# A change to a kernel

A Trainium2 kernel in raw Bass. Each change is traced through the code before it is run; then its result is given, and at the end why.

## The inputs

From the reference program:

~~~python
kernel_name = 'mk_decoder_preln_d4_seqx_r4_610c40'
~~~

The reference program's inputs, by name, type and shape:

~~~text
x: float32 [8, 256, 256]
ctx_1024: float32 [8, 256, 256]
mask_Bx1xSxS2_ik0: int32 [8, 1, 256, 256]
mask_Bx1xS2_ik0: int32 [8, 1, 256]
mask_BxS2_bk1: bool [8, 256]
L0_attn_in_proj_w: float32 [4864, 256]
L0_attn_in_proj_b: float32 [4864]
L0_attn_conv_w: float32 [2304, 4]
L0_attn_dt_bias: float32 [32]
L0_attn_A_log: float32 [32]
L0_attn_L: float32 [32, 15]
L0_attn_D: float32 [32]
L0_attn_norm_w: float32 [2048]
L0_attn_out_proj_w: float32 [256, 2048]
L0_attn_out_proj_b: float32 [256]
L0_xattn_Wq: float32 [256, 256]
L0_xattn_bq: float32 [256]
L0_xattn_Wk: float32 [256, 256]
L0_xattn_bk: float32 [256]
L0_xattn_Wv: float32 [256, 256]
L0_xattn_bv: float32 [256]
L0_xattn_Wo: float32 [256, 256]
L0_xattn_bo: float32 [256]
L0_ffn_gate_w: float32 [8, 256]
L0_ffn_gate_b: float32 [8]
L0_ffn_w1: float32 [8, 256, 256]
L0_ffn_b1: float32 [8, 256]
L0_ffn_w3: float32 [8, 256, 256]
L0_ffn_b3: float32 [8, 256]
L0_ffn_w2: float32 [8, 256, 256]
L0_ffn_b2: float32 [8, 256]
L0_ffn_ws1: float32 [512, 256]
L0_ffn_bs1: float32 [512]
L0_ffn_ws3: float32 [512, 256]
L0_ffn_bs3: float32 [512]
L0_ffn_ws2: float32 [256, 512]
L0_ffn_bs2: float32 [256]
L1_attn_Wq: float32 [256, 256]
L1_attn_Wk: float32 [256, 256]
L1_attn_Wv: float32 [256, 256]
L1_attn_Wo: float32 [256, 256]
L1_attn_bo: float32 [256]
L1_attn_w: float32 [16]
L1_attn_v: float32 [16]
L1_xattn_Wv: float32 [256, 256]
L1_xattn_Wk: float32 [256, 256]
L1_xattn_Wq: float32 [256, 256]
L1_xattn_Wo: float32 [256, 256]
L1_xattn_bo: float32 [256]
L1_ffn_w_gate: float32 [768, 256]
L1_ffn_w_up: float32 [768, 256]
L1_ffn_w_down: float32 [256, 768]
L2_attn_A: float32 [64]
L2_attn_B: float32 [64, 256]
L2_attn_C: float32 [256, 64]
L2_attn_D: float32 [256]
L2_attn_log_dt: float32 [256]
L2_ffn_switch_w: float32 [256, 8]
L2_ffn_switch_b: float32 [8]
L2_ffn_w1: float32 [8, 256, 1024]
L2_ffn_b1: float32 [8, 1024]
L2_ffn_w2: float32 [8, 1024, 256]
L2_ffn_b2: float32 [8, 256]
L3_attn_Wq: float32 [256, 256]
L3_attn_bq: float32 [256]
L3_attn_Wk: float32 [256, 256]
L3_attn_bk: float32 [256]
L3_attn_Wv: float32 [256, 256]
L3_attn_bv: float32 [256]
L3_attn_gamma: float32 [256]
L3_attn_beta: float32 [256]
L3_xattn_Wq: float32 [256, 512]
L3_xattn_Wkv: float32 [256, 1024]
L3_xattn_Wo: float32 [512, 256]
L3_xattn_ln_x_g: float32 [256]
L3_xattn_ln_x_b: float32 [256]
L3_xattn_ln_l_g: float32 [256]
L3_xattn_ln_l_b: float32 [256]
L3_xattn_ln_o_g: float32 [256]
L3_xattn_ln_o_b: float32 [256]
L3_ffn_gate_w: float32 [8, 256]
L3_ffn_we_gate: float32 [8, 256, 256]
L3_ffn_we_up: float32 [8, 256, 256]
L3_ffn_we_down: float32 [8, 256, 256]
L3_ffn_ws_gate: float32 [512, 256]
L3_ffn_ws_up: float32 [512, 256]
L3_ffn_ws_down: float32 [256, 512]
~~~

## The kernel

This version passes the check below. Parts that the changes do not touch are left out, as marked.

~~~python
from contextlib import ExitStack
import math
import numpy as np
import concourse.bass as bass
from concourse import mybir
P = 128
B, T, D = 8, 256, 256
N = B * T
NT = N // P
KD = D // P
TB = T // P
BLK = 512
NBLK = N // BLK
F32 = mybir.dt.float32
I32 = mybir.dt.int32
# ... lines 16 to 21 left out
ROWS = 8
# ... lines 23 to 39 left out
        self.filled, self.emptied, self.bufs = sig(name + "_filled"), sig(name + "_emptied"), bufs
# ... lines 41 to 52 left out
    def empty(self, ins):
        ins.then_inc(self.emptied, 1)
# ... lines 55 to 57 left out
    def link(self, ins):
        self.n += 1
        ins.then_inc(self.sem, 1)
        self.eng.wait_ge(self.sem, self.n)
class Core:
    def __init__(self, nc, ctx, dram):
        self.nc, self.dram = nc, dram
        sb = lambda name, shape, dt=F32: ctx.enter_context(nc.sbuf_tensor(name, shape, dt))
# ... lines 66 to 69 left out
        self.ident = sb("ident", [P, P])
# ... lines 71 to 77 left out
        self.banks = [ctx.enter_context(nc.psum_tensor(f"bank{i}", [P, BLK], F32)) for i in range(8)]
# ... lines 79 to 81 left out
        nc, sig = self.nc, Signals(self.nc, tag)
# ... lines 83 to 98 left out
    sig = Signals(nc, tag)
# ... lines 100 to 119 left out
    sig = Signals(nc, tag)
    with ExitStack() as stack:
        sb = c.tiles(stack, tag)
        stats = sb("stats", [P, NT, 6])
        mv = sb("mv", [P, NT, 2])
        rstd = sb("rstd", [P, NT, 3])
# ... lines 126 to 194 left out
def routed(c, tag, top, F, gated, biases, renorm=False, capacity=None, shared=0, context=None):
    nc, w = c.nc, c.dram
    R, M, KINDS, SM = 8, F // P, 1 + gated, shared // P
# ... lines 198 to 202 left out
    with ExitStack() as stack:
        sb = c.tiles(stack, tag)
        xn = sb("xn", [P, top, NT, W1])
        row_ids, spare_ids = sb("row_ids", [P, top, NT]), sb("spare_ids", [P, S])
        stats, mv, rstd = sb("stats", [P, NT, 6]), sb("mv", [P, NT, 2]), sb("rstd", [P, NT, 3])
        gate, gate_b = sb("gate", [P, KD, R]), sb("gate_b", [P, R])
        iota, less64 = sb("iota", [P, S]), sb("less64", [P, R])
        tri, tri16 = sb("tri", [P, 2, P]), sb("tri16", [P, 2, P], BF16)
        ones = sb("ones", [P, R])
        prob, tmp, spot = sb("prob", [P, NT, R]), sb("tmp", [P, NT, R]), sb("spot", [P, NT, R])
        onehot = [sb(f"onehot{k}", [P, NT, R]) for k in range(top)]
        taken = sb("taken", [P, NT + 1, R], BF16)
        best, wsum = sb("best", [P, top, NT]), sb("wsum", [P, NT])
        n_tiles, upto, before = sb("n_tiles", [P, R]), sb("upto", [P, R]), sb("before", [P, R])
# ... lines 217 to 248 left out
        sig = Signals(nc, tag)
# ... lines 250 to 254 left out
        EARLY, MID, LATE = ([0, 1], [2], [3]) if shared else ([], [], [])
        FIRST = len(EARLY) * SM * KINDS
# ... lines 257 to 647 left out
                    v.tensor_copy(taken[:, 0:NT, :], onehot[0][:]).then_inc(sig("taken"), 1)
                else:
                    v.tensor_tensor(taken[:, 0:NT, :], onehot[0][:], onehot[1][:], ALU.add).then_inc(sig("taken"), 1)
# ... lines 651 to 765 left out
def softmax_attention(c, tag, H, rows, MQ, KT, DV, kind, scale, norm=None):
    nc, w = c.nc, c.dram
    NK, C = KT * P, H * DV
# ... lines 769 to 772 left out
    KC = C // P
    G = P // (rows * twins)
# ... lines 775 to 780 left out
    W = sum(nk for _, _, nk in items[0][1])
    PER_ROW = n // G
    LA, NP, NPT, NSB, RLAG = (2, 12, 8, 8, 4) if twins == 2 else (2, 6, 4, 4, 3)
    total, steps = ROWS * n, ROWS * n // G
# ... lines 785 to 799 left out
        sb = c.tiles(stack, tag)
# ... lines 801 to 810 left out
        bias = [sb(f"bias{i}", [P, TB if kind == "pairs" else 1, NK]) for i in range(2)]
# ... lines 812 to 895 left out
        sig = Signals(nc, tag)
# ... lines 897 to 1145 left out
                            vec.tensor_scalar(b_[:], m_[:], 0.0, -1e20 * scale, ALU.is_equal, ALU.mult).then_inc(sig("bias"), 1)
# ... lines 1147 to 1150 left out
                            vec.tensor_scalar(b_[:, :, 0:T], b_[:, :, 0:T], 3e38, None, ALU.mult).then_inc(sig("bias"), 1)
# ... lines 1152 to 1191 left out
                    def reciprocal(g):
                        r, i = divmod(g, n)
                        dve.wait_ge(sig("exp"), S * (g + 1))
                        rs = rsum[r % 2][:, i, :]
                        vec.reciprocal(rs, rs).then_inc(sig("reciprocal"), 1)
# ... lines 1197 to 1278 left out
        sb = c.tiles(stack, "L2x")
        xb, cb, v = ([sb(f"{n}{i}", [P, TB, D]) for i in range(k)] for n, k in (("xb", 3), ("cb", 2), ("v", 3)))
        mask = [sb(f"mask{i}", [P, T], I32) for i in range(2)]
        bias = [sb(f"bias{i}", [P, T]) for i in range(2)]
# ... lines 1283 to 1285 left out
        sig = Signals(nc, "L2x")
# ... lines 1287 to 1367 left out
                            vec.tensor_scalar(bias[r % 2][:], mask[r % 2][:], -1e9, None, ALU.mult).then_inc(sig("bias"), 1)
# ... lines 1369 to 1387 left out
        sb = c.tiles(stack, "L3xn")
# ... lines 1389 to 1392 left out
def layer1_ffn(c):
    nc, w = c.nc, c.dram
    I = 768
    MI = I // P
# ... lines 1397 to 1401 left out
    with ExitStack() as stack:
        sb = c.tiles(stack, "L1f")
# ... lines 1404 to 1415 left out
        def scale_of(ch, vec, t, factor=None):
# ... lines 1417 to 1428 left out
        def clip(ch, vec, a, low=True):
# ... lines 1430 to 1432 left out
        sig = Signals(nc, "L1f")
        with nc.Block() as block:
# ... lines 1435 to 1437 left out
            def pieces(n):
                outer, inner = (MI, KD) if n != "down" else (KD, MI)
# ... lines 1440 to 1630 left out
def layer2_attn(c):
    nc, w = c.nc, c.dram
    L, S = 64, 64
# ... lines 1634 to 1637 left out
    with ExitStack() as stack:
        sb = c.tiles(stack, "L2a")
# ... lines 1640 to 1642 left out
        with ExitStack() as inner:
# ... lines 1644 to 1646 left out
            power, ones = sw("power", [P, L]), sw("ones", [P, P])
# ... lines 1648 to 1699 left out
        sig = Signals(nc, "L2a")
        with nc.Block() as block:
# ... lines 1702 to 1732 left out
            def _(dve):
# ... lines 1734 to 1742 left out
                def join(k):
# ... lines 1744 to 1746 left out
                    for q in range(2):
                        rows = slice(4 * q, 4 * q + 4)
# ... lines 1749 to 1751 left out
                    for q in range(2):
                        rows = slice(4 * q, 4 * q + 4)
# ... lines 1754 to 1769 left out
def layer3_attn(c):
    nc, w = c.nc, c.dram
    H, DH = 16, 16
    SHIFT = 0.21
    with ExitStack() as stack:
        sb = c.tiles(stack, "L3a")
# ... lines 1776 to 1779 left out
        ones, diag = sb("ones", [P, P]), sb("blockdiag", [P, P])
# ... lines 1781 to 1790 left out
        sig = Signals(nc, "L3a")
        with nc.Block() as block:
            qk_banks, v_bank, sum_bank, turned_bank, kv_bank, out_bank = c.banks[0:2], c.banks[2], c.banks[3], c.banks[4], c.banks[5], c.banks[6]
            @block.tensor
            def _(pe):
# ... lines 1796 to 1822 left out
                def gather(r):
                    qk, rot, v = qk_r[r % 2], rot_r[r % 2], v_r[r % 2]
# ... lines 1825 to 1877 left out
            def _(dve):
                ch = Chain(dve, sig("dve_chain"))
                vec = nc.vector
                def rotate(r):
                    qk, rot, tmp = qk_r[r % 2], rot_r[r % 2], tmp_r[r % 2]
# ... lines 1883 to 1892 left out
                def normaliser(r):
                    qk, tmp, z = qk_r[r % 2], tmp_r[r % 2], z_r[r % 2]
# ... lines 1895 to 1907 left out
                def residual(r):
                    res, z, stats, mv, rstd = res_r[r % 2], z_r[r % 2], stats_r[r % 2], mv_r[r % 2], rstd_r[r % 2]
# ... lines 1910 to 1922 left out
                def finish(r):
                    res, mv, rstd = res_r[r % 2], mv_r[r % 2], rstd_r[r % 2]
# ... lines 1925 to 1946 left out
def layer0_xattn(c):
    nc, w = c.nc, c.dram
    H, DH, G = 16, 16, 4
    STEPS = H // G
    with ExitStack() as stack:
        sb = c.tiles(stack, "L0x")
# ... lines 1953 to 1956 left out
        ones, twin = sb("ones", [P, P]), sb("twin", [P, 2])
# ... lines 1958 to 1964 left out
        att = [sb(f"att{i}", [P, 3 * P]) for i in range(2 * G)]
# ... lines 1966 to 1971 left out
        sig = Signals(nc, "L0x_z")
# ... lines 1973 to 1983 left out
        sig = Signals(nc, "L0x")
        with nc.Fori(0, B // ROWS) as turn:
            with nc.Block() as block:
# ... lines 1987 to 1993 left out
                def _(pe):
# ... lines 1995 to 2009 left out
                    def prefix(r):
                        pe.wait_ge(sig("k"), r + 1)
                        bank = d_ring.claim(pe)
                        tri, k_ = causal[:, 0:P], k[r % 2]
# ... lines 2014 to 2105 left out
                def _(pool):
                    tt = nc.gpsimd.tensor_tensor
                    def keys(r):
# ... lines 2109 to 2118 left out
                def _(dve):
# ... lines 2120 to 2128 left out
                    def keys(r):
# ... lines 2130 to 2132 left out
                    def divide(r):
                        dve.wait_ge(sig("inverse"), KD * (r + 1))
                        dve.wait_ge(sig("weighted"), STEPS * (r + 1))
                        for t in range(TB):
                            ts = slice(t * P, (t + 1) * P)
# ... lines 2138 to 2148 left out
                    def add(r):
# ... lines 2150 to 2153 left out
                        dve.wait_ge(d_ring.emptied, d_ring.n_out)
# ... lines 2155 to 2183 left out
def layer0_attn(c):
    nc, w = c.nc, c.dram
    H, HD, DI, KC = 32, 64, 2048, 4
    MH = H * 16 // P
    MX = 18
    NPX, NPH = MX // 2, H // 2
# ... lines 2190 to 2209 stand in the diff
            keys.append(("SS", rho - 2, 0))
        if a % GRP == 2 and 0 <= s - 6 and s - 6 < PAIRS:
            keys.append(("O", (s - 6) // GRP, 0))
        if a % GRP == 3 and 0 <= s + 1 < PAIRS:
            keys.append(("E", s + 1, 0))
            keys += [("Z", s + 1, 0), ("Z", s + 3, 0)]
        return keys
    steps = range(FIRST, LAST)
# ... lines 2218 to 2222 left out
    with ExitStack() as stack:
        sb = c.tiles(stack, "L0a")
        wd = sb("wd", [P, 2, KD, MH * P])
        wout = sb("wout", [P, DI // P, D])
        norm = sb("norm", [P, DI // P])
        bz, bx, bd = sb("bz", [P, DI // P]), sb("bx", [P, MX]), sb("bd", [P, 2, MH])
        conv = sb("conv", [P, MX, KC])
# ... lines 2230 to 2243 stand in the diff
        xc = [sb(f"xc{i}", [P, 2, KC - 1 + T]) for i in range(3)]
        xf = [sb(f"xf{i}", [P, 2, T]) for i in range(4)]
        bc = sb("bc", [P, 2, T])
        pre, sp = sb("pre", [P, 2, MH, T]), sb("sp", [P, 2, MH, T])
        gcT = sb("gcT", [P, MH, T])
# ... lines 2249 to 2255 stand in the diff
        ex = [sb(f"ex{i}", [P, 2, T]) for i in range(3)]
        xs = [sb(f"xs{i}", [P, TB, T]) for i in range(2)]
# ... lines 2258 to 2261 left out
        ss = sb("ss", [P, TB, 4])
        stats, mv, rstd = sb("stats", [P, NT, 6]), sb("mv", [P, NT, 2]), sb("rstd", [P, NT, 3])
        normed = lambda n, j: xs[j // 2][:, j % 2, :] if n == 3 else (yzT if n == 1 else zT)[:, j, :]
        sig = Signals(nc, "L0a")
        with nc.Block() as block:
            rv = Ring(sig, "rv", c.banks[0:2])
# ... lines 2268 to 2272 left out
            def taken(eng, key):
                eng.wait_ge(emptied_by(key), n_emptied[key])
# ... lines 2275 to 2278 left out
            def _(sync):
                sync.dma_start(c.x[:, 0:4, :], c.dram["x"][:, 0:4, :]).then_inc(sig("x_first"), 16)
                for s in steps:
                    for what, rho, n in items_at(s):
                        if what == "X":
                            q = chunk(rho, n)
                            if q >= 3:
                                sync.wait_ge(sig("misc"), index[("X", *divmod(q - 3, NPX))] + 1)
                            sync.dma_start(wx[q % 3][:], w["L0a_wx"][:, :, n * 2 * P:(n + 1) * 2 * P]).then_inc(sig(f"wx{q % 3}"), 16)
# ... lines 2288 to 2294 stand in the diff
                            sync.dma_start(to, come_from).then_inc(sig("late_consts"), 16)
                    if s == FIRST + 9:
                        sync.dma_start(wout[:], w["L0a_wout"]).then_inc(sig("wout"), 16)
                    if s % GRP == 3 and 0 <= s + 1 < PAIRS:
# ... lines 2299 to 2302 left out
                        sync.dma_start(wz[b % 2][:], w["L0a_wz"][:, :, i * P:(i + GRP) * P]).then_inc(sig(f"wz{b % 2}"), 16)
                sync.wait_ge(sig("valued"), PAIRS - NPH)
# ... lines 2305 to 2307 left out
            def _(pe):
# ... lines 2309 to 2316 left out
                def turn_x(n, k):
                    bank = claim(("N", n, k))
                    if n == 0 and k == 0:
                        pe.wait_ge(sig("ident"), 16)
                    pe.wait_ge(sig("normed"), n + 1)
                    for j in range(4):
                        last = tp(bank[:, j * P:(j + 1) * P], normed(n, j)[:, k * P:(k + 1) * P], c.ident[:])
# ... lines 2324 to 2331 stand in the diff
                            last = mm(bank[:, j * T:(j + 1) * T], wx[q % 3][:, k, j * P:(j + 1) * P], x(k), start=(k == 0), stop=(k == KD - 1))
                    last.then_inc(sig("misc"), 1)
# ... lines 2334 to 2339 stand in the diff
                        for k in range(KD):
                            last = mm(bank[:, j * T:(j + 1) * T], wd[:, i, k, (m + j) * P:(m + j + 1) * P], x(k), start=(k == 0), stop=(k == KD - 1))
# ... lines 2342 to 2349 left out
                def inner(rho, _):
# ... lines 2351 to 2354 left out
                def turn_rows(what, rho, t):
                    bank = claim((what, rho, t))
                    pe.wait_ge(sig("direct" if what == "TU" else "offset"), rho + 1)
# ... lines 2358 to 2369 left out
                def output(q, _):
                    bank = claim(("O", q, 0))
                    pe.wait_ge(sig("yz"), GRP * (q + 1))
                    if q == 0:
                        pe.wait_ge(sig("wout_scaled"), 1)
# ... lines 2375 to 2380 left out
                def squares(r, _):
                    bank = claim(("SS", r, 0))
                    pe.wait_ge(sig("summed"), (NPH // 2 - 1) * (r + 1))
# ... lines 2384 to 2387 left out
                def picks(g):
                    r, i = divmod(g, NPH)
                    if i == 0:
                        pe.wait_ge(sig("R"), r + 1)
                    two = [None, None]
                    for j in range(2):
                        for d in range(2):
                            if j == 0:
                                two[d] = rv.claim(pe)
                            h = 2 * (i + d) + j
                            rows = slice(h % 8 // 2 * 32, h % 8 // 2 * 32 + 32)
                            last = mm(two[d][:, j * T:(j + 1) * T], pick[rows, j, :], R[r % 2][rows, h // 8, :], start=True, stop=True)
# ... lines 2400 to 2406 stand in the diff
                    bank, (r, i) = claim(("E", g, 0)), divmod(g, NPH)
                    pe.wait_ge(sig("far_scales"), 2 * (r + 1))
                    for d in range(GRP):
                        last = mm(bank[:, d * P:(d + 1) * P], pick8[:, d, :], R8[r % 2][:, i // GRP, :], start=True, stop=True)
# ... lines 2411 to 2417 left out
                def values(g):
# ... lines 2419 to 2424 left out
                    pe.wait_ge(sig("att"), g + 1)
# ... lines 2426 to 2428 left out
                    for t in range(TB):
                        ts = slice(t * P, (t + 1) * P)
# ... lines 2431 to 2436 left out
                for s in steps:
# ... lines 2438 to 2441 left out
                    if s == -2:
                        pe.wait_ge(sig("late_consts"), 16 * len(late_consts))
# ... lines 2444 to 2451 left out
            def _(act):
                a = nc.scalar.activation
                def empty(ins, key):
                    ins.then_inc(emptied_by(key), 1)
# ... lines 2456 to 2473 left out
                def far_scales(rho):
                    act.wait_ge(sig("nb"), rho + 1)
                    a(R8[rho % 2][:], R8[rho % 2][:], ACT.Exp).then_inc(sig("far_scales"), 1)
                    a(source_w[rho % 2][:], nb[rho % 2][:, 0, :], ACT.Exp).then_inc(sig("far_scales"), 1)
                def decays(rho, n):
                    key = ("D", rho, n)
                    bank = turned_out(act, key)
                    if n == 0 and rho:
                        act.wait_ge(sig("R"), rho)
# ... lines 2483 to 2487 left out
                    for j in range(2):
                        last = a(pre[:, i, m + j, :], bank[:, j * T:(j + 1) * T], ACT.Identity, bias=bd[:, i, m + j:m + j + 1],
                                 scale=lcol[:, m + j:m + j + 1] if i == 0 else 1.0)
                    empty(last, key)
                def take_x_turned(n, k):
                    key = ("N", n, k)
                    bank = turned_out(act, key)
# ... lines 2495 to 2501 stand in the diff
                    if q >= 3:
# ... lines 2503 to 2506 left out
                def first_tap(rho, p):
# ... lines 2508 to 2515 left out
                    for j in range(2):
                        a(xf[q % 4][:, j, :], xc[q % 3][:, j, 0:T], ACT.Copy, scale=conv[:, 2 * p + j, 0:1]).then_inc(sig("tap"), 1)
                def silu(rho, p):
# ... lines 2519 to 2522 left out
                    a((bc if p == 0 else xf[q % 4])[:], xf[q % 4][:], ACT.Silu).then_inc(sig("silu"), 1)
                def take_x(rho, p):
                    key = ("XT", rho, p)
                    bank = turned_out(act, key)
                    if p == 1 and rho >= 2:
                        act.wait_ge(sig("valued"), NPH * (rho - 1))
                    empty(a(xt[rho % 2][:, :, (p - 1) * T:p * T], bank[:].rearrange("p (t e) -> p t e", t=TB), ACT.Copy), key)
# ... lines 2530 to 2538 left out
                def square(g):
                    r, k = g // NPH, g % NPH // 2
                    act.wait_ge(sig("yz"), g + 2)
                    if k == 0 and r:
                        turned_out(act, ("SS", r - 1, 0))
                    n = (NPH // 2 - 1) * r + k
                    if k and n >= 3:
# ... lines 2546 to 2551 stand in the diff
                spreads(1, slice(0, 4))
                act.wait_ge(sig("first_consts"), 16 * len(first_consts))
                act.wait_ge(sig("pads"), 3)
                for s in steps:
                    rho, at = s // NPH + 1, s % NPH
# ... lines 2557 to 2571 stand in the diff
                                decays(rho, n)
# ... lines 2573 to 2615 stand in the diff
                def add_squares(g):
                    r, k = g // NPH, g % NPH // 2
                    pool.wait_ge(sig("squared"), g // 2 + 1)
                    if k:
                        n = (NPH // 2 - 1) * r + k
# ... lines 2621 to 2632 stand in the diff
            def _(dve):
# ... lines 2634 to 2636 left out
                def empty(ins, key):
                    ins.then_inc(emptied_by(key), 1)
                by_head = lambda a: a.rearrange("p t (h d) -> p t h d", d=HD)
                def variance(ts):
# ... lines 2641 to 2643 left out
                    for t in ts:
                        last = vec.bn_aggr(mv[:, t, :], stats[:, t, :])
# ... lines 2646 to 2655 stand in the diff
                        last = vec.tensor_scalar(normed(n, j), c.x[:, t, :], mv[:, t, 0:1], rstd[:, t, 2:3], ALU.subtract, ALU.mult)
                    last.then_inc(sig("normed"), 1)
                def values(n):
# ... lines 2659 to 2666 left out
                    vec.tensor_tensor(by_head(xs[n % 2][:]), by_head(xt[r % 2][:, :, (p - 1) * T:p * T]),
                       coef[r % 2][:, :, hs].unsqueeze(3).to_broadcast([P, TB, 4, HD]), ALU.mult).then_inc(sig("xs"), 1)
                    if p == 1:
                        dve.wait_ge(sig("far_scales"), 2 * (r + 1))
                    vec.tensor_tensor(xw[n % 2][:].rearrange("p (h d) -> p h d", d=HD), by_head(xt[r % 2][:, :, (p - 1) * T:p * T])[:, 0],
                       source_w[r % 2][:, hs].unsqueeze(2).to_broadcast([P, 4, HD]), ALU.mult).then_inc(sig("xw"), 1)
# ... lines 2673 to 2675 left out
                    empty(vec.tensor_tensor(far[g // 2 % 2][:], bank, rise[g // GRP % 2][:, g % GRP:g % GRP + 2, :], ALU.mult), ("F", g, 0))
# ... lines 2677 to 2687 left out
                def masked_rows(g):
# ... lines 2689 to 2704 stand in the diff
                    dve.wait_ge(sig("valued"), g + 1)
                    taken(dve, ("Z", g - g % 2, 0))
# ... lines 2707 to 2709 left out
                    taken(dve, ("F", g - g % 2, 0))
                    ch.link(vec.tensor_tensor(y_bank[:, P:T], y_bank[:, P:T], far[g // 2 % 2][:, g % 2, :], ALU.add))
# ... lines 2712 to 2752 stand in the diff
                    for t in range(TB):
                        key = ("TU", rho, t)
                        bank = turned_out(dve, key)
                        empty(vec.tensor_scalar(coef[rho % 2][:, t, :], heads(bank), qdiag[:, t:t + 1], None, ALU.mult), key)
                    taken(dve, ("TU", rho, TB - 1))
# ... lines 2758 to 2766 stand in the diff
                def biases(rho):
                    for t in range(TB):
                        key = ("TN", rho, t)
# ... lines 2770 to 2772 left out
                    vec.sem_inc(sig("nb"), 1)
# ... lines 2774 to 2778 left out
                def mean_square(r):
                    key = ("SS", r, 0)
                    bank = turned_out(dve, key)
                    empty(vec.tensor_scalar(ss[:, :, 1], bank[:, 0:TB], 1.0 / DI, 1e-5, ALU.mult, ALU.add), key)
                    taken(dve, key)
# ... lines 2784 to 2790 stand in the diff
                    xr = c.x[:, r * TB:(r + 1) * TB, :]
# ... lines 2792 to 2801 stand in the diff
                vec.tensor_tensor(bd[:, 1, :], bd[:, 1, :], dtb[:], ALU.add).then_inc(sig("bd"), 1)
                for s in steps:
                    rho, at = s // NPH + 1, s % NPH
# ... lines 2805 to 2808 left out
                    if 0 <= s < PAIRS:
                        attend(s)
                    if s % 2 == 0 and 0 <= s < PAIRS:
# ... lines 2812 to 2855 stand in the diff
def pack(inputs):
    i = {k: np.asarray(v) for k, v in inputs.items()}
    a = {}
    def rows(w):
# ... lines 2860 to 2974 left out
        sig = Signals(nc, "last")
# ... lines 2976 to 2993 left out
~~~

## The check

Each version is built for the chip and then run in the instruction-level simulator with its race detector on. The run must end, and the outputs must be finite and agree with the reference within bounds. A version can fail by a data race, a semaphore race, a deadlock, NaN or inf, wrong values, a read of memory that it has not written, or a refusal by the build. The simulator fills memory that was never written with NaN and refuses most reads of bytes that still belong to an earlier tile. The race detector takes semaphore waits and drains, with what follows from them, as order. Queue order serves between TensorE's matmuls and transposes, except in the row-tile case below; on another engine it does not order a compute instruction's write after an earlier compute instruction's read, whatever the distance. It also counts as data races, when nothing orders them, two engines on one PSUM bank and 32-partition quadrant, reads included; two matmuls from different row tiles of one tiling mode into one bank and quadrant; and two Pool instructions in which different Q7 cores both read or both write the same 16 partitions, the cores being counted from each operand's start partition. A wait on an engine's compute instruction covers its earlier compute instructions. Most reads of SBUF or PSUM bytes last written under another tensor's name are refused, padding included.

## Change 1, to the kernel above

~~~diff
--- before.py
+++ after.py
@@ -2190,20 +2190,22 @@
     PAIRS = B * NPH
     GRP = 4
     NZ, NY = 7, 6
-    A_AT = {0: [("X", 0), ("X", 1)], 1: [("D", 0)], 2: [("D", 1), ("D", 2)], 3: [("D", 3), ("X", 2)], 4: [("XT", 1), ("QK", 0)],
-            6: [("TU", 0), ("TU", 1)], 7: [("X", 3)], 8: [("X", 4), ("XT", 2), ("TN", 0), ("TN", 1)], 9: [("X", 5)], 10: [("X", 6)],
-            12: [("X", 7), ("XT", 3), ("XT", 4), ("XT", 5)], 13: [("X", 8)]}
-    CONV_AT = {0: 0, 1: 1, 3: 2, 7: 3, 8: 4, 9: 5, 10: 6, 12: 7, 13: 8}
-    SILU_AT = {3: (0, 1), 7: (2,), 11: (3, 4, 5), 15: (6, 7, 8)}
+    A_AT = {0: [("D", 0), ("D", 1)], 1: [("D", 2), ("D", 3)], 4: [("X", 0), ("X", 1)], 5: [("X", 2)], 8: [("X", 3), ("X", 4)],
+            9: [("X", 5), ("QK", 0), ("XT", 1), ("XT", 2)], 10: [("TU", 0), ("TU", 1)], 12: [("X", 6), ("X", 7), ("TN", 0), ("TN", 1)],
+            13: [("X", 8), ("XT", 3), ("XT", 4), ("XT", 5)]}
+    CONV_AT = {4: 0, 5: 1, 6: 2, 8: 3, 9: 4, 10: 5, 12: 6, 13: 7, 14: 8}
+    SILU_AT = {7: (0, 1, 2), 11: (3, 4, 5), 15: (6, 7, 8)}
     BLOCK_AT = {13: (1, 2), 14: (3,)}
     FIRST, LAST = -NPH, PAIRS + 6
     def items_at(s):
         rho, a = s // NPH + 1, s % NPH
-        keys = [("XT", rho - 1, p) for p in (6, 7, 8)] if a == 0 and 1 <= rho <= B else []
+        keys = []
         if rho < B:
             keys += [("N", 0, 0), ("N", 0, 1)] if s == FIRST else []
             keys += [(what, rho, n) for what, n in A_AT.get(a, [])]
             keys += [("N", n, k) for n in BLOCK_AT.get(a, []) for k in range(KD)] if rho == 0 else []
+        if a == 1 and 1 <= rho <= B:
+            keys += [("XT", rho - 1, p) for p in (6, 7, 8)]
         if s % 2 == 1 and 0 <= s - 1 and s - 1 < PAIRS:
             keys.append(("F", s - 1, 0))
         if a == 3 and rho >= 2:
@@ -2230,14 +2232,14 @@
         lcol, nega, dtb = sb("lcol", [P, MH]), sb("nega", [P, MH]), sb("dtb", [P, MH])
         dh, bo = sb("dh", [P, H]), sb("bo", [P, D])
         pick, pick8 = sb("pick", [P, 2, P]), sb("pick8", [P, GRP, P])
-        um, vm, tri = sb("um", [P, T]), sb("vm", [P, P]), sb("tri", [P, P])
-        ones = sb("ones", [P, P])
+        um, vm, near = sb("um", [P, T]), sb("vm", [P, P]), sb("near", [P, 3, P])
+        ones, tiny = near[:, 1, :], sb("tiny", [P, 1])
         row = lambda n: w[n].rearrange("(a n) -> a n", a=1)
         first_consts = [(bx[:], w["L0a_bx"]), (conv[:], w["L0a_conv"]), (bd[:], w["L0a_bd"]), (lcol[:], w["L0a_l"]), (dtb[:], w["L0a_dtb"]),
                         (nega[:], w["L0a_alog"])]
         late_consts = [(norm[:], w["L0a_norm"]), (bz[:], w["L0a_bz"]), (dh[:], row("L0a_d").to_broadcast([P, H])),
                        (bo[:], row("L0a_bo").to_broadcast([P, D])), (pick[:], w["L0a_pick"]), (pick8[:], w["L0a_pick8"]), (um[:], w["L0a_u"]),
-                       (vm[:], w["L0a_v"]), (tri[:], w["tri_strict_ones"][:, 0, :]), (ones[:], w["tri_strict_ones"][:, 1, :])]
+                       (vm[:], w["L0a_v"]), (near[:, 0:2, :], w["tri_strict_ones"][:, 0:2, :]), (near[:, 2, :], w["tri_strict_ones"][:, 0, :])]
         wx = [sb(f"wx{i}", [P, KD, 2 * P]) for i in range(3)]
         wz = [sb(f"wz{i}", [P, KD, GRP * P]) for i in range(2)]
         zT, yzT = sb("zT", [P, NZ, T]), sb("yzT", [P, NY, T])
@@ -2249,7 +2251,7 @@
         R, R8 = ([sb(f"{n}{i}", [P, MH, k]) for i in range(2)] for n, k in (("R", T), ("R8", P)))
         nb, coef = ([sb(f"{n}{i}", [P, TB, H]) for i in range(2)] for n in ("nb", "coef"))
         qk = [sb(f"qk{i}", [P, 3 * P]) for i in range(2)]
-        gend = sb("gend", [P, MH, TB])
+        gend = sb("gend", [P, MH])
         rise = [sb(f"rise{i}", [P, GRP, P]) for i in range(2)]
         qdiag, dtmp = sb("qdiag", [P, TB]), sb("dtmp", [P, TB, P])
         ru = [sb(f"ru{i}", [P, 2, T]) for i in range(2)]
@@ -2288,7 +2290,7 @@
                     if s == FIRST:
                         for i, name in enumerate(("L0a_wdl", "L0a_wdt")):
                             sync.dma_start(wd[:, i], w[name]).then_inc(sig(f"wd{i}"), 16)
-                    if s == FIRST + 3:
+                    if s == FIRST + 5:
                         for n in range(1, NBLK):
                             sync.dma_start(c.x[:, 4 * n:4 * n + 4, :], c.dram["x"][:, 4 * n:4 * n + 4, :]).then_inc(sig("x_others"), 16)
                         for to, come_from in late_consts:
@@ -2324,8 +2326,6 @@
                     last.then_inc(sig("misc"), 1)
                 def project(rho, p):
                     bank, x, q = claim(("X", rho, p)), rows_of(rho), chunk(rho, p)
-                    if p == 0 and rho % 2 == 0:
-                        taken(pe, ("N", rho // 2, KD - 1))
                     pe.wait_ge(sig(f"wx{q % 3}"), 16 * (q // 3 + 1))
                     for j in range(2):
                         for k in range(KD):
@@ -2334,6 +2334,8 @@
                 def decays(rho, n):
                     bank, x = claim(("D", rho, n)), rows_of(rho)
                     i, m = n // 2, n % 2 * 2
+                    if n == 0 and rho % 2 == 0:
+                        taken(pe, ("N", rho // 2, KD - 1))
                     if rho == 0 and m == 0:
                         pe.wait_ge(sig(f"wd{i}"), 16)
                     for j in range(2):
@@ -2400,7 +2402,7 @@
                             if j == 1:
                                 rv.fill(last)
                 def exponents(g):
-                    pe.wait_ge(sig("ru"), g + 1)
+                    pe.wait_ge(rv.emptied, g + 1)
                     bank = rs.claim(pe)
                     rs.fill(mm(bank[:], vm[:], ru[g % 2][:].rearrange("p j t -> p (j t)"), start=True, stop=True))
                 def rises(g, _):
@@ -2495,7 +2497,9 @@
                     empty(a(c.xT[:, k, n * BLK:(n + 1) * BLK], bank[:], ACT.Copy), key)
                 def spreads(n, rows):
                     act.wait_ge(sig("var_eps"), n)
-                    a(rstd[:, rows, 1], rstd[:, rows, 0], ACT.Sqrt).then_inc(sig("std"), 1)
+                    a(rstd[:, rows, 1], rstd[:, rows, 0], ACT.Ln).then_inc(sig("log_var"), 1)
+                    act.wait_ge(sig("log_var"), n)
+                    a(rstd[:, rows, 2], rstd[:, rows, 1], ACT.Exp, scale=-0.5).then_inc(sig("rstd"), 1)
                 def biased(rho, p):
                     key, q = ("X", rho, p), chunk(rho, p)
                     bank = turned_out(act, key)
@@ -2546,6 +2550,7 @@
                         act.wait_ge(sig("summed"), n - 2)
                     pair = yzT[:, g % NY:g % NY + 2, :].rearrange("p k t -> p (k t)")
                     a(sq[n % 2][:] if k else sum_sq[:], pair, ACT.Square).then_inc(sig("squared"), 1)
+                nc.scalar.preload_act_table_set("natural_log_exp_and_others")
                 act.dma_start(c.ident[:], c.dram["ident"]).then_inc(sig("ident"), 16)
                 for to, come_from in first_consts:
                     act.dma_start(to, come_from).then_inc(sig("first_consts"), 16)
@@ -2557,15 +2562,17 @@
                     if s == FIRST:
                         for k in range(KD):
                             take_x_turned(0, k)
-                    if s == FIRST + 7:
+                    if s == FIRST + 8:
                         spreads(2, slice(4, NT))
                     if s == -1:
                         act.wait_ge(sig("late_consts"), 16 * len(late_consts))
                     if 0 <= s < PAIRS:
                         exps(s)
-                    if at == 0 and 1 <= rho <= B:
-                        for p in (6, 7, 8):
-                            take_x(rho - 1, p)
+                    if at == 4 and rho >= 2:
+                        act.wait_ge(sig("mean_sq"), rho - 1)
+                        a(ss[:, :, 2], ss[:, :, 1], ACT.Ln).then_inc(sig("log_mean_sq"), 1)
+                        act.wait_ge(sig("log_mean_sq"), rho - 1)
+                        a(ss[:, :, 3], ss[:, :, 2], ACT.Exp, scale=-0.5).then_inc(sig("rms"), 1)
                     if rho < B:
                         for what, n in A_AT.get(at, []):
                             if what == "D":
@@ -2573,43 +2580,44 @@
                             if what == "X":
                                 biased(rho, n)
                                 first_tap(rho, n)
-                            if what == "XT" and at == 4:
-                                pass
-                            elif what == "XT":
+                            if what == "XT":
                                 take_x(rho, n)
                         if rho == 0:
                             for n in BLOCK_AT.get(at, []):
                                 for k in range(KD):
                                     take_x_turned(n, k)
-                        if at == 4 and rho == 0:
+                        if at == 13:
+                            far_scales(rho)
+                    if at == 1 and 1 <= rho <= B:
+                        for p in (6, 7, 8):
+                            take_x(rho - 1, p)
+                    if s % 2 == 0 and 0 <= s - 4 < PAIRS:
+                        square(s - 4)
+                    if rho < B:
+                        if at == 2 and rho == 0:
                             a(nega[:], nega[:], ACT.Exp).then_inc(sig("a"), 1)
-                        if at == 4:
+                        if at == 2:
                             for i in range(2):
                                 act.wait_ge(sig("magnitude"), 2 * rho + i + 1)
                                 a(sp[:, i], sp[:, i], ACT.Exp, scale=-1.0).then_inc(sig("exp"), 1)
                             for i in range(2):
                                 act.wait_ge(sig("exp"), 2 * rho + i + 1)
                                 a(sp[:, i], sp[:, i], ACT.Ln, bias=1.0).then_inc(sig("log1p"), 1)
-                            take_x(rho, 1)
-                        if at == 9:
-                            far_scales(rho)
-                        if at == 6:
-                            act.wait_ge(sig("floored"), rho + 1)
-                            a(sp[:, 0], sp[:, 0], ACT.Ln).then_inc(sig("logs"), 1)
-                            a(sp[:, 1], sp[:, 1], ACT.Ln).then_inc(sig("logs"), 1)
-                    if s % 2 == 0 and 0 <= s - 4 < PAIRS:
-                        square(s - 4)
-                    if at in SILU_AT:
+                        if at == 5:
+                            act.wait_ge(sig("direct"), rho + 1)
+                            act.wait_ge(sig("steps"), rho + 1)
+                            for i in range(2):
+                                a(sp[:, i], sp[:, i], ACT.Ln, bias=tiny[:, 0:1]).then_inc(sig("logs"), 1)
+                    if at % GRP == 3:
+                        nc.scalar.preload_act_table(ACT.Silu)
                         if rho < B:
-                            for p in SILU_AT[at]:
+                            for p in SILU_AT.get(at, ()):
                                 silu(rho, p)
                         if 0 <= s + 1 < PAIRS:
                             take_rises(s + 1)
                             gates(s + 1)
                             gates(s + 3)
-                    if at == 4 and rho >= 2:
-                        act.wait_ge(sig("mean_sq"), rho - 1)
-                        a(ss[:, :, 2], ss[:, :, 1], ACT.Sqrt).then_inc(sig("rms"), 1)
+                        nc.scalar.preload_act_table_set("natural_log_exp_and_others")
             @block.gpsimd
             def _(pool):
                 tt = nc.gpsimd.tensor_tensor
@@ -2621,12 +2629,20 @@
                         if k > 1:
                             pool.wait_ge(sig("summed"), n - 1)
                         tt(sum_sq[:], sum_sq[:], sq[n % 2][:], ALU.add).then_inc(sig("summed"), 1)
-                pool.wait_ge(sig("late_consts"), 16 * len(late_consts))
-                pool.wait_ge(sig("wout"), 16)
-                for k in range(DI // P):
-                    last = nc.gpsimd.tensor_scalar(wout[:, k, :], wout[:, k, :], norm[:, k:k + 1], None, ALU.mult)
-                last.then_inc(sig("wout_scaled"), 1)
+                def scale_steps(rho):
+                    pool.wait_ge(sig("softplus"), rho + 1)
+                    for m in range(MH):
+                        last = nc.gpsimd.tensor_scalar(R[rho % 2][:, m, :], sp[:, 1, m, :], nega[:, m:m + 1], None, ALU.mult)
+                    last.then_inc(sig("steps"), 1)
                 for s in steps:
+                    if s % NPH == 3 and s // NPH + 1 < B:
+                        scale_steps(s // NPH + 1)
+                    if s == FIRST + 10:
+                        pool.wait_ge(sig("late_consts"), 16 * len(late_consts))
+                        pool.wait_ge(sig("wout"), 16)
+                        for k in range(DI // P):
+                            last = nc.gpsimd.tensor_scalar(wout[:, k, :], wout[:, k, :], norm[:, k:k + 1], None, ALU.mult)
+                        last.then_inc(sig("wout_scaled"), 1)
                     if s % 2 == 0 and 0 <= s - 4 < PAIRS:
                         add_squares(s - 4)
             @block.vector
@@ -2646,10 +2662,6 @@
                     ch.link(last)
                     rows = slice(ts[0], ts[-1] + 1)
                     vec.tensor_scalar(rstd[:, rows, 0], mv[:, rows, 1], 1e-5, None, ALU.add).then_inc(sig("var_eps"), 1)
-                def inverse(n, ts):
-                    dve.wait_ge(sig("std"), n)
-                    rows = slice(ts[0], ts[-1] + 1)
-                    ch.link(vec.reciprocal(rstd[:, rows, 2], rstd[:, rows, 1]))
                 def normalised(n):
                     for j in range(4):
                         t = 4 * n + j
@@ -2689,16 +2701,13 @@
                     bank = rv.take(dve)
                     if g >= 2:
                         dve.wait_ge(rs.filled, g - 1)
-                    ins = vec.tensor_tensor(ru[g % 2][:], bank[:].rearrange("p (j t) -> p j t", j=2),
-                                            um[:].unsqueeze(1).to_broadcast([P, 2, T]), ALU.mult)
-                    ins.then_inc(sig("ru"), 1)
-                    dve.wait_ge(sig("ru"), g + 1)
-                    vec.sem_inc(rv.emptied, 1)
+                    rv.empty(vec.tensor_tensor(ru[g % 2][:], bank[:].rearrange("p (j t) -> p j t", j=2),
+                                               um[:].unsqueeze(1).to_broadcast([P, 2, T]), ALU.mult))
                 def attend(g):
                     dve.wait_ge(rs.emptied, g + 1)
-                    near = qk[g // NPH % 2][:].rearrange("p (k t) -> p k t", k=3)[:, 0:3:2, :]
+                    inner = qk[g // NPH % 2][:].rearrange("p (k t) -> p k t", k=3)[:, 0:3:2, :]
                     weights = ex[g % 3][:].rearrange("p j (b t) -> p j b t", b=TB)
-                    vec.tensor_tensor(weights, weights, near.unsqueeze(1).to_broadcast([P, 2, TB, P]), ALU.mult).then_inc(sig("att"), 1)
+                    vec.tensor_tensor(weights, weights, inner.unsqueeze(1).to_broadcast([P, 2, TB, P]), ALU.mult).then_inc(sig("att"), 1)
                 def gated(g):
                     if g == 0:
                         turned_out(dve, ("N", 1, KD - 1))
@@ -2712,41 +2721,33 @@
                     vec.tensor_tensor(yzT[:, g % NY, :], y_bank[:, 0:T], zT[:, g % NZ, :], ALU.mult).then_inc(sig("yz"), 1)
                 def magnitude(rho, i):
                     taken(dve, ("D", rho, 2 * i + 1))
-                    vec.scalar_tensor_tensor(out=f(sp[:, i]), in0=f(pre[:, i]), scalar=-1.0, in1=f(pre[:, i]),
-                                             op0=ALU.mult, op1=ALU.max).then_inc(sig("magnitude"), 1)
+                    vec.tensor_scalar(f(sp[:, i]).bitcast(I32), f(pre[:, i]).bitcast(I32), 0x7FFFFFFF, None, ALU.bitwise_and).then_inc(sig("magnitude"), 1)
                 def softplus(rho):
                     for i in range(2):
                         dve.wait_ge(sig("log1p"), 2 * rho + i + 1)
                         last = vec.scalar_tensor_tensor(out=f(sp[:, i]), in0=f(pre[:, i]), scalar=0.0, in1=f(sp[:, i]),
                                                         op0=ALU.max, op1=ALU.add)
-                    ch.link(last)
+                    last.then_inc(sig("softplus"), 1)
+                    dve.wait_ge(sig("softplus"), rho + 1)
+                    vec.tensor_tensor(f(pre[:, 1]), f(sp[:, 0]), f(sp[:, 1]), ALU.mult).then_inc(sig("direct"), 1)
                 def scan(rho):
                     g = R[rho % 2]
-                    vec.tensor_tensor(f(pre[:, 1]), f(sp[:, 0]), f(sp[:, 1]), ALU.mult).then_inc(sig("direct"), 1)
-                    for m in range(MH):
-                        last = vec.tensor_scalar(g[:, m, :], sp[:, 1, m, :], nega[:, m:m + 1], None, ALU.mult)
-                    ch.link(last)
-                    dve.wait_ge(sig("direct"), rho + 1)
-                    vec.tensor_scalar(f(sp[:, 0]), f(sp[:, 0]), 1e-9, None, ALU.max)
-                    vec.tensor_scalar(f(sp[:, 1]), f(sp[:, 1]), 1e-37, None, ALU.max).then_inc(sig("floored"), 1)
+                    dve.wait_ge(sig("steps"), rho + 1)
                     for m in range(MH):
                         for t in range(TB):
-                            ts = slice(t * P, (t + 1) * P)
-                            last = vec.tensor_tensor_scan(gcT[:, m, ts], ones[:], g[:, m, ts], 0.0, ALU.mult, ALU.add)
+                            first, end = t * P, (t + 1) * P - 1
+                            back = lambda a: a[:, m, first:end][:, ::-1]
+                            after = lambda a: a[:, m, first + 1:end + 1][:, ::-1]
+                            last = vec.tensor_tensor_scan(back(gcT), ones[:, 0:P - 1], after(g), 0.0, ALU.mult, ALU.subtract)
                     ch.link(last)
-                    by_block = gcT[:].rearrange("p m (b t) -> p m b t", b=TB)
-                    ch.link(vec.tensor_copy(gend[:], by_block[:, :, :, P - 1]))
-                    ch.link(vec.tensor_tensor(by_block, by_block, gend[:].unsqueeze(3).to_broadcast([P, MH, TB, P]), ALU.subtract))
+                    ch.link(vec.tensor_tensor(gend[:], g[:, :, P], gcT[:, :, P], ALU.subtract))
                 heads = lambda bank: bank[:].rearrange("p (h j) -> p h j", j=16)[:, :, 0]
                 def products(rho):
                     key = ("QK", rho, 0)
                     bank = turned_out(dve, key)
-                    vec.tensor_tensor(dtmp[:, 0, :], bank[:, 0:P], c.ident[:], ALU.mult)
-                    ch.link(vec.tensor_tensor(dtmp[:, 1, :], bank[:, T:T + P], c.ident[:], ALU.mult))
-                    of_row = qk[rho % 2]
-                    vec.tensor_tensor(of_row[:, 0:P], bank[:, 0:P], tri[:], ALU.mult)
-                    vec.tensor_copy(of_row[:, P:T], bank[:, P:T])
-                    empty(vec.tensor_tensor(of_row[:, T:3 * P], bank[:, T:3 * P], tri[:], ALU.mult), key)
+                    blocks = bank[:, 0:3 * P].rearrange("p (k t) -> p k t", k=3)
+                    ch.link(vec.tensor_tensor(dtmp[:], blocks[:, 0:3:2, :], c.ident[:].unsqueeze(1).to_broadcast([P, TB, P]), ALU.mult))
+                    empty(vec.tensor_tensor(qk[rho % 2][:].rearrange("p (k t) -> p k t", k=3), blocks, near[:], ALU.mult), key)
                     taken(dve, key)
                     ch.link(vec.tensor_reduce(qdiag[:], dtmp[:], AX.X, ALU.add))
                 def direct(rho):
@@ -2758,9 +2759,9 @@
                     vec.tensor_tensor(coef[rho % 2][:], coef[rho % 2][:], dh[:].unsqueeze(1).to_broadcast([P, TB, H]), ALU.add).then_inc(sig("coef"), 1)
                 def levels(rho):
                     dve.wait_ge(sig("logs"), 2 * rho + 1)
-                    ch.link(vec.tensor_tensor(f(sp[:, 0]), f(sp[:, 0]), f(pre[:, 0]), ALU.min))
+                    ch.link(vec.scalar_tensor_tensor(out=f(sp[:, 0]), in0=f(sp[:, 0]), scalar=math.log(1e-9), in1=f(pre[:, 0]), op0=ALU.max, op1=ALU.min))
                     ch.link(vec.tensor_tensor(f(R[rho % 2][:]), f(sp[:, 0]), f(gcT[:]), ALU.add))
-                    vec.tensor_tensor(R8[rho % 2][:], R[rho % 2][:, :, P:T], gend[:, :, 1:TB].to_broadcast([P, MH, P]), ALU.add).then_inc(sig("R"), 1)
+                    vec.tensor_tensor(R8[rho % 2][:], R[rho % 2][:, :, P:T], gend[:].unsqueeze(2).to_broadcast([P, MH, P]), ALU.add).then_inc(sig("R"), 1)
                 def offset(rho):
                     dve.wait_ge(sig("logs"), 2 * rho + 2)
                     vec.tensor_tensor(f(sp[:, 1]), f(sp[:, 1]), f(gcT[:]), ALU.subtract).then_inc(sig("offset"), 1)
@@ -2784,7 +2785,6 @@
                     vec.sem_inc(sig("mean_sq"), 1)
                 def finish(r):
                     dve.wait_ge(sig("rms"), r + 1)
-                    ch.link(vec.reciprocal(ss[:, :, 3], ss[:, :, 2]))
                     for t in range(TB):
                         last = vec.scalar_tensor_tensor(out=yacc[:, t, :], in0=yacc[:, t, :], scalar=ss[:, t, 3:4], in1=bo[:], op0=ALU.mult, op1=ALU.add)
                     ch.link(last)
@@ -2792,10 +2792,12 @@
                     vec.tensor_tensor(xr, xr, yacc[:], ALU.add)
                 for i in range(3):
                     vec.memset(xc[i][:, :, 0:KC - 1], 0.0).then_inc(sig("pads"), 1)
+                vec.memset(gcT[:].rearrange("p m (b t) -> p m b t", b=TB)[:, :, :, P - 1], 0.0)
+                vec.memset(tiny[:], 1e-37).then_inc(sig("tiny"), 1)
                 dve.wait_ge(sig("pads"), 3)
                 dve.wait_ge(sig("x_first"), 16)
                 variance(range(4))
-                inverse(1, range(4))
+                dve.wait_ge(sig("rstd"), 1)
                 normalised(0)
                 dve.wait_ge(sig("first_consts"), 16 * len(first_consts))
                 vec.tensor_tensor(bd[:, 0, :], bd[:, 0, :], lcol[:], ALU.mult).then_inc(sig("bd"), 1)
@@ -2812,44 +2814,43 @@
                         values(s // 2)
                     if s % 2 == 1 and 0 <= s - 1 < PAIRS:
                         across(s - 1)
+                    if at == 3 and rho >= 2:
+                        mean_square(rho - 2)
                     if rho < B:
-                        if at == 2:
+                        if at == 1:
                             magnitude(rho, 0)
-                        if at == 3:
                             magnitude(rho, 1)
                         if at == 3 and rho == 0:
+                            dve.wait_ge(sig("a"), 1)
+                            ch.link(vec.tensor_scalar(nega[:], nega[:], -1.0, None, ALU.mult))
+                        if at == 3:
+                            softplus(rho)
+                        if at == 6 and rho == 0:
                             dve.wait_ge(sig("x_others"), 16 * (NBLK - 1))
                             variance(range(4, NT))
-                        if at == 4 and rho == 0:
                             dve.wait_ge(sig("late_consts"), 16 * len(late_consts))
-                        if at == 4:
-                            softplus(rho)
+                        if at == 7:
+                            scan(rho)
+                        if at == 9:
                             products(rho)
-                        if at == 5 and rho == 0:
-                            dve.wait_ge(sig("a"), 1)
-                            ch.link(vec.tensor_scalar(nega[:], nega[:], -1.0, None, ALU.mult))
-                        if at == 5:
-                            scan(rho)
-                        if at == 6:
+                        if at == 10:
                             direct(rho)
+                        if at == 11:
+                            offset(rho)
                             levels(rho)
-                        if at == 7:
-                            offset(rho)
-                        if at == 8:
+                        if at == 12:
                             biases(rho)
                         if at in CONV_AT:
                             convolve(rho, CONV_AT[at])
                         if at == 11 and rho == 0:
-                            inverse(2, range(4, NT))
+                            dve.wait_ge(sig("rstd"), 2)
                             for n in range(1, NBLK):
                                 if n == 2:
                                     turned_out(dve, ("N", 0, KD - 1))
                                 normalised(n)
                     if at % GRP == 2 and 0 <= s - 6 < PAIRS:
                         output((s - 6) // GRP)
-                    if at == 3 and rho >= 2:
-                        mean_square(rho - 2)
-                    if at == 5 and rho >= 2:
+                    if at == 4 and rho >= 2:
                         finish(rho - 2)
         sig.clear()
         sig.close()
~~~

### Trace

1. Hunks in order.
- Schedule tables move D, X, XT, QK, TU, TN, the convolutions and the silus.
- `tri` and `ones` become `near` [P,3,P]. `tiny` is new, and `gend` shrinks to [P,MH].
- The late DMAs go to FIRST+5.
- The `("N", ...)` wait moves from `project` to `decays`. `exponents` waits on `rv.emptied`.
- `spreads` and the rms step use Ln then Exp, with new semaphores `log_var`, `rstd`, `log_mean_sq`. Table preloads are added.
- Pool gains `scale_steps`, which writes `R`.
- DVE: `magnitude` becomes a bit mask, `scan` runs backwards, `products` is merged, `levels` applies the floor, and the calls move.

2. Scan arithmetic. Before, gcT[t] was cum[t] minus cum[end], that is minus the sum of g over u>t in the block. Now `back(gcT)` covers first..end-1 reversed (127 columns), and `after(g)` covers first+1..end reversed (127). State is 1*state - g, so column 126 gets -g[127] and column 0 gets -(g[1]+...+g[127]). Column 127 must be 0: `vec.memset(gcT[:]...[:, :, :, P - 1], 0.0)` writes it once and the scan never touches it. `gend = g[P] - gcT[P]` equals g[128]+...+g[255], the old `gend[:, :, 1]`. All of it agrees.

3. Who writes `R` now? Pool does first, after `pool.wait_ge(sig("softplus"), rho + 1)`, and DVE still does in `levels`. Could PE `picks` of row rho-2 still read that buffer? Row rho-2's last pair is s=16(rho-1)-1, and softplus(rho) is issued at s=16(rho-1)+3. By then DVE has taken those picks through `rv.take(dve)` in `masked_rows`, so the wait covers the PE reads. DVE's own R8 read in levels(rho-2) is earlier on DVE and is covered too. `nega` is exponentiated at ACT step 2 and negated with `ch.link` before softplus at step 3. `scan` waits `steps`. Closed.

4. `sp` and `pre`. ACT's in-place Ln at step 5 waits `direct` (DVE's read of both halves) and `steps` (Pool's read of sp[:,1]). `tiny` has no wait of its own, but `direct` is a later DVE instruction and covers the memset. The `direct` multiply overwrites pre[:,1] only after waiting `softplus`, which covers both reads of pre. The next row's ACT write to `pre` waits `R` >= rho. levels(rho-1) follows direct(rho-1), which had taken the TU banks, so PE's reads are covered. sp[:,1] is rewritten at the next step 1, after `biases` took TN.

5. Values. The floor max(ln(x+1e-37), ln 1e-9) followed by min with `pre[:, 0]` matches the old clamp before the log. exp(-0.5 ln v) is the reciprocal root. Masking the sign bit gives |x|; the Trainium skill's scalar-operand page says raw-bit mode passes bits and a raw 32-bit immediate, so the I32 views are legal.

6. `near`. Plane 0 is strict tri, plane 1 ones, plane 2 tri, loaded by two DMAs; `late_consts` still has ten entries. First reads are in `scan` at step 7 and `products` at step 9, after DVE's wait in step 6. In `products` each instruction has at most one PSUM input and the shapes are [P,2,P] and [P,3,P]. `dtmp` is linked. The growth is about half a KiB per partition, small.

7. `exponents`: does `rv.emptied` >= g+1 prove `ru` is written? `rv.empty(...)` puts the increment on the very instruction that writes `ru`, one per g. Yes. Rewriting ru[g%2] still waits `rs.filled`.

8. Convolution buffers. xc has 3: X3 and X4 at 8 need convolutions 0 and 1 at 4 and 5; X6 and X7 at 12 need 3 and 4 at 8 and 9; X8 at 13 needs 5 at 10; the next X0 to X2 at 4 and 5 need 6 to 8 at 12 to 14. Silu 2 at 7 follows convolution 2 at 6, silu 5 at 11 follows 5 at 10, and silu 8 at 15 follows 8 at 14.

9. xf has 4: does first_tap stall for ever? X5 (step 9) reuses p1's buffer and XT1 comes later in the same step. X7 (step 12) reuses p3's and XT3 is in step 13. X8 reuses p4's and XT4 follows it. The wait in `first_tap` is left out; the old table had X7 ahead of XT3 in one step, so a wait on PE's transpose ahead of ACT's copy was already met. `biased` empties X7's bank before `first_tap`. PE then has TN0 and TN1 (emptied by DVE at 12), X8, XT3. If three banks are shared, XT3 needs TN0's bank and XT4 needs TN1's; XT5 after X8, XT3 and XT4 needs X8's bank, which `biased` released. PE's other work in step 13 stands in left-out lines; exps(12) and attend(12) are already issued by then. No cycle is shown, though this is tight.

10. Cross-engine order at steps 1 to 5. D2 and D3 at 1, then XT6 to XT8, in the same order on PE and ACT. DVE magnitude at 1, ACT exp/ln at 2, DVE softplus at 3, Pool at 3, ACT logs at 5. The last add_squares of row r falls at step 2, before Pool's scale_steps at 3; SS and `mean_square` at 3; ACT's rms at 4 before its X items; `finish` at 4. The tail ends at s=PAIRS+5, which is step 5 of rho=B+1, so the last row's finish at step 4 runs. No cycle.

11. Startup. D0 in step FIRST waits N(0,1) emptied, which ACT does first in that step; `wd` is sent at FIRST. `bd` is prepared before the DVE loop; the ACT wait on it is left out, and D was the first reader before as well. var_eps 2 comes at DVE 6, spreads(2) at ACT 8, and the `rstd` wait at DVE 11. Pool's wout scaling at FIRST+10 follows the DMA at FIRST+9. wx prefetch still waits for X of q-3.

12. Other hazards. gcT rewritten by scan(rho) follows readers offset and levels(rho-1), and levels' `ch.link` covers both. ss column 3 is rewritten by ACT after `mean_sq`, which follows the previous finish. R8 is exponentiated after `nb`, later than `R` on DVE.

13. Forecast: no fault follows from the printed lines. The riskiest new access is Pool's write to `R`, closed by `pool.wait_ge(sig("softplus"), rho + 1)`. What risk remains is a cycle around xf at steps 12 and 13, then a builder objection to the reversed slices, the bitcast immediate or the preload calls. A pass is the likeliest.

Verdict before the run: it passes the check (chance of passing: 73 in 100).

### Result

The version deadlocked.

~~~text
DeadlockException: Deadlock detected!
simulate(): machine quiescent with 9 timeline(s) still parked — deadlock:
  Core 0: PE waits for DVE, DVE waits for PE.
  The program has branches, so an instruction said to be still to come may never run.
  Core 0: PE is stuck at I-785 (EventSemaphore, just before kernel.py:2418): L0a_misc_emptied_dve (Sem127) is 10 and must be >= 11. DVE I-8190 (TensorTensor, kernel.py:2688) would add 1, but comes 1 instruction after I-8189, where DVE is stuck; 133 more instructions would add to it.
  Core 0: DVE is stuck at I-8189 (EventSemaphore, just before kernel.py:2688): L0a_misc (Sem117) is 61 and must be >= 62. PE I-787 (Matmult, kernel.py:2418) would add 1, but comes 2 instructions after I-785, where PE is stuck; 354 more instructions would add to it.
  Core 0: ACT is stuck at I-5330 (Activation, kernel.py:2468): L0a_rs_filled (Sem107) is 10 and must be >= 11. PE I-790 (Matmult, kernel.py:2407) would add 1, but comes 4 instructions after I-785, where PE is stuck; 117 more instructions would add to it.
  Core 0: PL is stuck at I-7549 (EventSemaphore, just before kernel.py:2631): L0a_squared (Sem153) is 3 and must be >= 4. ACT I-5336 (Activation, kernel.py:2552) would add 1, but comes 5 instructions after I-5330, where ACT is stuck; 60 more instructions would add to it.
~~~

## Trying a fix

PE waits for `L0a_misc_emptied_dve` 11 and DVE for `L0a_misc` 62. Recounting `items_at`: row 0 gives DVE five emptied keys, then F0, F2, F4, O0 and F6 make 10; in step 9 QK is the 11th. The same list gives F8 the 62nd fill, after X5, QK, XT1 and XT2. F8's claim likely wants the bank used three keys earlier, QK's. But DVE runs `across(s - 1)` before `products(rho)`, so it waits for F8 while PE waits for QK's emptying. Change 1 set this off by putting QK and `products` in odd step 9, where an F key exists; step 4 had none. A repair must make DVE empty in key order. Step 8 has no F, and `silu` of piece 0 is issued at 7. TU, TN, SS and O already keep list order.

~~~diff
--- before.py
+++ after.py
@@ -2191,6 +2191,6 @@
     GRP = 4
     NZ, NY = 7, 6
-    A_AT = {0: [("D", 0), ("D", 1)], 1: [("D", 2), ("D", 3)], 4: [("X", 0), ("X", 1)], 5: [("X", 2)], 8: [("X", 3), ("X", 4)],
-            9: [("X", 5), ("QK", 0), ("XT", 1), ("XT", 2)], 10: [("TU", 0), ("TU", 1)], 12: [("X", 6), ("X", 7), ("TN", 0), ("TN", 1)],
+    A_AT = {0: [("D", 0), ("D", 1)], 1: [("D", 2), ("D", 3)], 4: [("X", 0), ("X", 1)], 5: [("X", 2)], 8: [("X", 3), ("X", 4), ("QK", 0)],
+            9: [("X", 5), ("XT", 1), ("XT", 2)], 10: [("TU", 0), ("TU", 1)], 12: [("X", 6), ("X", 7), ("TN", 0), ("TN", 1)],
             13: [("X", 8), ("XT", 3), ("XT", 4), ("XT", 5)]}
     CONV_AT = {4: 0, 5: 1, 6: 2, 8: 3, 9: 4, 10: 5, 12: 6, 13: 7, 14: 8}
@@ -2832,5 +2832,5 @@
                         if at == 7:
                             scan(rho)
-                        if at == 9:
+                        if at == 8:
                             products(rho)
                         if at == 10:
~~~

In step 8 QK is the only key that DVE empties, and F8 follows in step 9 on both engines, so the emptied counts agree with program order. `near` is loaded before step 6 ends, and `qk` of the other parity serves the running attention. The new risk is that XT2's claim in step 9 waits for `products` in DVE's step 8, behind left-out waits. A later cycle at steps 12 and 13, or a race that the deadlock hid, also weighs. Chance of passing: 80 in 100.

The patched version passed the check.

The run confirms that no deadlock is left with QK and `products` in step 8; the patched version was not run on a chip. This cures the fault: both engines now take QK before F8. It gives up only the change's placement of QK and `products` in step 9 and keeps the rest. The reuse of a bank three keys later was a guess at the left-out `claim`, and the passing run does not prove that distance. The printed lines offer other places to mend: the DVE loop could call `products(rho)` before `across(s - 1)` in step 9, or `items_at` could append the F key before the `A_AT` items. Whether either passes the check rests partly on left-out lines.

## Why change 1 failed

The rule is that two engines sharing a bank rotation and a counted emptied semaphore must take their common keys in one order; otherwise each can wait for something queued behind the other's wait. It comes from the printed order of `items_at` set against the DVE loop.

In the passing kernel F also came after the `A_AT` items, but QK, TU and TN sat at even steps, while F occurs only at odd ones. A chip would hang too; the Trainium skill's page on debugging hangs names unsatisfiable semaphore waits as a cause (not run).

The trace in hindsight. No step visited the pair QK and F at step 9 of the schedule. Step 10 of the trace compared the cross-engine order for schedule steps 1 to 5 and the tail, and then said "No cycle." Step 9 of the trace examined shared-bank claims for TN, X8 and XT at schedule steps 12 and 13, and never placed `("F", s - 1, 0)` among them. It was assumed that PE's item order still agreed with DVE's call order after the tables moved.

Row 0's QK falls at s=-7, where no F exists, so tracing row 0 alone shows nothing. The first collision is at s=9, in row 1, and only a trace of a row that overlaps attention reaches it.

Step 13 therefore named the wrong risk: neither xf nor a builder objection stopped the run, and the patched version passed with both left as they were. Its statement that no fault follows from the printed lines was false too, since the printed table, `items_at` and the DVE loop together show the opposite orders.

To carry over. When a schedule table moves items that share a bank rotation and an emptied counter, write the producer's item order beside the consumer's call order for each step, including items appended by a separate parity condition. Here an item emptied by DVE moved from an even to an odd step, where it met F.
